# A change to a kernel

A Trainium2 kernel in Tile for eight cores. Each change is traced through the code before it is run; then its result is given, and at the end why.

## The inputs

From the reference program:

~~~python
kernel_name = 'mk_decoder_preln_d1_seqx_r8_06e241'
~~~

The reference program's inputs, by name, type and shape, before any split over the cores:

~~~text
x: bfloat16 [32, 64, 256]
ctx_1024: bfloat16 [32, 64, 128]
L0_attn_Wq: bfloat16 [256, 2048]
L0_attn_Wk: bfloat16 [256, 2048]
L0_attn_Wv: bfloat16 [256, 2048]
L0_attn_Ww: bfloat16 [256, 2048]
L0_attn_cq: bfloat16 [2048, 4]
L0_attn_ck: bfloat16 [2048, 4]
L0_attn_cv: bfloat16 [2048, 4]
L0_attn_Wf1: bfloat16 [256, 128]
L0_attn_Wf2: bfloat16 [128, 2048]
L0_attn_Wb: bfloat16 [256, 16]
L0_attn_Wg1: bfloat16 [256, 128]
L0_attn_Wg2: bfloat16 [128, 2048]
L0_attn_bg2: bfloat16 [2048]
L0_attn_norm_w: bfloat16 [128]
L0_attn_Wo: bfloat16 [2048, 256]
L0_xattn_Wq: bfloat16 [256, 2048]
L0_xattn_Wk: bfloat16 [128, 2048]
L0_xattn_Wv: bfloat16 [128, 2048]
L0_xattn_Wo: bfloat16 [2048, 256]
L0_xattn_gq: bfloat16 [128]
L0_xattn_gk: bfloat16 [128]
L0_ffn_gate_w: bfloat16 [8, 256]
L0_ffn_expert_w: bfloat16 [8, 256, 256]
L0_ffn_expert_b: bfloat16 [8, 256]
~~~

## The kernel

This version passes the check below.

~~~python
from contextlib import ExitStack
import ml_dtypes
import numpy as np
from concourse import mybir
import concourse.bass as bass
from concourse.kernels.custom_comms.mesh import tile_mesh_allgather_device
BF = mybir.dt.bfloat16
F16 = mybir.dt.float16
F32 = mybir.dt.float32
F32R = mybir.dt.float32r
U16 = mybir.dt.uint16
ACT = mybir.ActivationFunctionType
ALU = mybir.AluOpType
AX = mybir.AxisListType
CAP = 1.0e30
SCALE = 128 ** -0.5
def input_shard_spec():
    c = ("core_a", "core_b", "hbm")
    return {"x": (c, None, None), "ctx_1024": (c, None, None)}
def _consts():
    idx = np.arange(128)
    b, s = idx // 64, idx % 64
    ch = s // 32
    same = (b[:, None] == b[None, :]) & (ch[:, None] == ch[None, :])
    ident = np.eye(128)
    m1 = np.where(same, np.where(idx[:, None] <= idx[None, :], 0.5, -0.5), 0.0)
    rb, rh, rs = idx // 64, (idx % 64) // 32, idx % 32
    base = np.where(
        b[:, None] == rb[None, :],
        np.where(s[:, None] >= 32, -0.5, np.where(s[:, None] > rs[None, :], -1.0, 0.0)),
        0.0,
    )
    sel = (b[:, None] == rb[None, :]) & (s[:, None] == rs[None, :])
    mask1 = (same & (idx[:, None] <= idx[None, :])) * 1.0
    ch_, cb_ = idx // 64, (idx % 64) // 32
    mask2 = ((rh[:, None] == ch_[None, :]) & (rb[:, None] == cb_[None, :])) * 1.0
    a = (rh[None, :] == 0) * 1.0
    cat = np.concatenate(
        [ident, m1, base * a, base * (1 - a), sel * a, sel * (1 - a), np.ones((128, 128))], axis=1
    ).astype(ml_dtypes.bfloat16)
    f = np.concatenate([np.eye(128), mask1 * SCALE, mask2 * SCALE], axis=1).astype(np.float32)
    pm = np.concatenate([np.tile(mask1, (1, 4)), np.tile(mask2, (1, 2))], axis=1).astype(np.uint16)
    return cat, pm, f
def kernel(tc, ins, outs):
    nc = tc.nc
    V, S, G, T = nc.vector, nc.scalar, nc.gpsimd, nc.tensor
    out = outs[0]
    cat, pm, fc = _consts()
    cat_d = nc.inline_tensor(cat, name="kc_cat")
    pm_d = nc.inline_tensor(pm, name="kc_pm")
    fc_d = nc.inline_tensor(fc, name="kc_f")
    with ExitStack() as st:
        cp = st.enter_context(tc.tile_pool(name="const", bufs=1))
        wp = st.enter_context(tc.tile_pool(name="work", bufs=2))
        psA = st.enter_context(tc.tile_pool(name="psA", bufs=2, space=bass.MemoryType.PSUM))
        psB = st.enter_context(tc.tile_pool(name="psB", bufs=2, space=bass.MemoryType.PSUM))
        psC = st.enter_context(tc.tile_pool(name="psC", bufs=3, space=bass.MemoryType.PSUM))
        ps2 = st.enter_context(tc.tile_pool(name="ps2", bufs=1, space=bass.MemoryType.PSUM))
        def mkpt(pool, tag):
            def f(name, dt=F32):
                n = 512 if dt in (F32, F32R) else 1024
                return pool.tile([128, n], dt, tag=tag, name=name + tag)
            return f
        ptA, ptB, ptC = mkpt(psA, "A"), mkpt(psB, "B"), mkpt(psC, "C")
        pts = (ptA, ptB)
        def merge(*gens):
            gens = list(gens)
            while gens:
                for g in list(gens):
                    try:
                        next(g)
                    except StopIteration:
                        gens.remove(g)
                yield
        def run(*gens):
            gens = [list(g) if isinstance(g, tuple) else [g, 1] for g in gens]
            while gens:
                for g in list(gens):
                    for _ in range(g[1]):
                        try:
                            next(g[0])
                        except StopIteration:
                            gens.remove(g)
                            break
        def P(shape, dt, name, tag=None):
            return cp.tile(shape, dt, name=name, tag=tag or name)
        def W(shape, dt, name, tag=None):
            return wp.tile(shape, dt, name=name, tag=tag or name)
        def W3(shape, dt, name, tag=None):
            return wp.tile(shape, dt, name=name, tag=tag or name, bufs=2)
        def W4(shape, dt, name):
            return wp.tile(shape, dt, name=name, tag=name, bufs=3)
        last_ln = [None]
        last_T = {}
        def act(o, i, f, **kw):
            ins_ = S.activation(o, i, f, **kw)
            if f in (ACT.Exp, ACT.Tanh, ACT.Silu):
                tc.add_manual_dep(ins_.ins, last_ln[0].ins.name,
                                  mybir.DependencyInfo(mybir.DependencyClass.NoSync, mybir.DependencyReason.DATA), reason="table order")
            if f == ACT.Silu:
                last_ln[0] = ins_
            return ins_
        mhalf = P([128, 8], F32, "mhalf")
        G.memset(mhalf[:], -0.5)
        S.preload_act_table_set("softplus")
        xs = P([128, 2, 256], BF, "xs")
        nc.sync.dma_start(out=xs[:], in_=ins["x"][:, :, :].rearrange("b s d -> (b s) d").rearrange("(a p) d -> p a d", p=128))
        cst = P([128, 896], BF, "cst")
        nc.scalar.dma_start(out=cst[:], in_=cat_d[:, :])
        ident, m1, m2a, m2b, sela, selb, ones = [cst[:, i * 128:(i + 1) * 128] for i in range(7)]
        def ld2(key, n, name):
            t = P([128, 2, n], BF, name)
            nc.sync.dma_start(out=t[:], in_=ins[key][:, :].rearrange("(a p) n -> p a n", p=128))
            return t
        wf1 = ld2("L0_attn_Wf1", 128, "wf1")
        wf2 = W([128, 2048], BF, "wf2", "ex")
        nc.sync.dma_start(out=wf2[:], in_=ins["L0_attn_Wf2"][:, :])
        cr = W([16, 3, 512], BF, "cr", "E")
        for i, k in enumerate(("cv", "ck", "cq")):
            nc.scalar.dma_start(out=cr[:, i, :], in_=ins["L0_attn_" + k][:, :].rearrange("(h p) i -> h (p i)", p=128))
        br = P([16, 128], BF, "br")
        nc.scalar.dma_start(out=br[:], in_=ins["L0_attn_bg2"][:].rearrange("(h p) -> h p", p=128))
        wq = [{k: W([128, 2, 512], BF, "W" + k) for k in "wkqv"} for _ in range(4)]
        def loadW(r):
            for k in "wkqv":
                nc.sync.dma_start(out=wq[r][k][:], in_=ins["L0_attn_W" + k][:, r * 512:(r + 1) * 512].rearrange("(a p) n -> p a n", p=128))
        wg1 = ld2("L0_attn_Wg1", 128, "wg1")
        wb = ld2("L0_attn_Wb", 16, "wb")
        loadW(0)
        cx = P([128, 2, 128], BF, "cx")
        nc.sync.dma_start(out=cx[:], in_=ins["ctx_1024"][:, :, :].rearrange("b s d -> (b s) d").rearrange("(a p) d -> p a d", p=128))
        xwk = P([128, 2048], BF, "xwk")
        xwv = P([128, 2048], BF, "xwv")
        nc.sync.dma_start(out=xwk[:], in_=ins["L0_xattn_Wk"][:, :])
        wg2 = [W([128, 512], BF, "wg2") for _ in range(4)]
        def loadg(r):
            nc.sync.dma_start(out=wg2[r][:], in_=ins["L0_attn_Wg2"][:, r * 512:(r + 1) * 512])
        loadg(0)
        fcs = P([128, 384], F32, "fcs")
        nc.sync.dma_start(out=fcs[:], in_=fc_d[:, :])
        eyef, mk1, mk2 = fcs[:, 0:128], fcs[:, 128:256], fcs[:, 256:384]
        vr = P([3, 128], BF, "vr")
        for i, k in enumerate(("L0_attn_norm_w", "L0_xattn_gq", "L0_xattn_gk")):
            nc.sync.dma_start(out=vr[i:i + 1, :], in_=ins[k][:].rearrange("(a p) -> a p", a=1))
        pmk = P([128, 768], U16, "pmk")
        nc.sync.dma_start(out=pmk[:], in_=pm_d[:, :])
        loadW(1)
        loadg(1)
        wo = P([128, 16, 256], BF, "wo")
        nc.sync.dma_start(out=wo[:], in_=ins["L0_attn_Wo"][:, :].rearrange("(h p) n -> p h n", p=128))
        nc.sync.dma_start(out=xwv[:], in_=ins["L0_xattn_Wv"][:, :])
        xwq = [W([128, 2, 512], BF, "xwq", "W" + k) for k in "wkqv"]
        raw = P([128, 2, 16, 128], F16, "raw")
        l = P([128, 2, 2048], F16, "l")
        xwo = [P([128, 8, 256], BF, "xwo%d" % i, ("xwk", None)[i]) for i in range(2)]
        eb = P([8, 256], BF, "eb")
        gw8 = P([8, 256], BF, "gw8")
        def late_loads(r):
            if r == 1:
                for i in range(2):
                    nc.sync.dma_start(out=xwo[i][:], in_=ins["L0_xattn_Wo"][i * 1024:(i + 1) * 1024, :].rearrange("(h p) n -> p h n", p=128))
                nc.sync.dma_start(out=eb[:], in_=ins["L0_ffn_expert_b"][:, :])
                nc.sync.dma_start(out=gw8[:], in_=ins["L0_ffn_gate_w"][:, :])
            if r in (1, 2):
                loadW(r + 1)
                loadg(r + 1)
            if r == 3:
                for c in range(4):
                    nc.sync.dma_start(out=xwq[c][:], in_=ins["L0_xattn_Wq"][:, c * 512:(c + 1) * 512].rearrange("(a p) n -> p a n", p=128))
        one = P([128, 1], F32, "one")
        V.memset(one[:], 1.0)
        def layernorm(src, dst, a, tag):
            s6 = W([128, 6], F32, "s6" + tag)
            mv = W([128, 2], F32, "mv" + tag)
            V.bn_stats(s6[:], src)
            V.bn_aggr(mv[:], s6[:])
            V.tensor_scalar(mv[:, 1:2], mv[:, 1:2], 1e-5, None, op0=ALU.add)
            yield
            G.tensor_tensor(mv[:, 1:2], mv[:, 1:2], mhalf[:, 0:1], op=ALU.pow)
            V.tensor_scalar(dst, src, mv[:, 0:1], mv[:, 1:2], op0=ALU.subtract, op1=ALU.mult)
        def keep_warm(src, n, pt=ptC):
            p = pt("warm")
            for _ in range(n):
                T.matmul(p[:], id16[:], src, start=True, stop=True)
        def transpose_tok(hn, d, a):
            p = pts[a]("ptr", F16)
            for k in range(2):
                T.transpose(p[:, k * 128:(k + 1) * 128], hn[:, k * 128:(k + 1) * 128], id16[:])
            V.tensor_copy(d[:, :, a * 128:(a + 1) * 128], p[:, 0:256].rearrange("p (k t) -> p k t", k=2))
        id16 = P([128, 128], F16, "id16")
        V.tensor_copy(id16[:], ident)
        hT = P([128, 2, 256], F16, "hT")
        def ln1(a):
            hn = W([128, 256], F16, "hn")
            yield from layernorm(xs[:, a, :], hn[:], a, "1")
            transpose_tok(hn, hT, a)
        for _ in merge(ln1(0), ln1(1)):
            pass
        def rank1(w, name):
            p = ptC("pr" + name)
            for k in range(2):
                T.matmul(p[:, 0:256], w[:, k, :], hT[:, k, :], start=(k == 0), stop=(k == 1))
            d = P([128, 256], F16, name)
            V.tensor_copy(d[:], p[:, 0:256])
            return d
        f1T = rank1(wf1, "f1T")
        for c in range(4):
            for a in range(2):
                sl = slice(c * 512, (c + 1) * 512)
                p = pts[a]("pz")
                T.matmul(p[:], f1T[:, a * 128:(a + 1) * 128], wf2[:, sl], start=True, stop=True)
                last_ln[0] = S.activation(l[:, a, sl], p[:], ACT.Softplus, scale=-1.0)
        cw = {}
        for i, k in enumerate(("cv", "ck", "cq")):
            p = ptC("pcw", BF)
            v = cr[:, i, :].rearrange("h (p i) -> h i p", i=4)
            for j in range(4):
                T.transpose(p[:, j * 16:(j + 1) * 16], v[:, j, :], ident[0:16, 0:16])
            cw[k] = P([128, 16, 4], BF, "cw" + k)
            V.tensor_scalar(cw[k][:], p[:, 0:64].rearrange("p (i h) -> p h i", i=4), 0.5, None, op0=ALU.mult)
        pv_ = ptC("pvec", BF)
        T.transpose(pv_[:, 0:16], br[:], ident[0:16, 0:16])
        T.transpose(pv_[:, 16:19], vr[:], ident[0:3, 0:3])
        bgh = P([128, 16], F32, "bgh")
        V.tensor_scalar(bgh[:], pv_[:, 0:16], 0.5, None, op0=ALU.mult)
        nrm = P([128, 4], F32, "nrm")
        V.tensor_copy(nrm[:, 0:3], pv_[:, 16:19])
        V.tensor_scalar(nrm[:, 3:4], nrm[:, 1:2], nrm[:, 2:3], SCALE, op0=ALU.mult, op1=ALU.mult)
        nw, gqk = nrm[:, 0:1], nrm[:, 3:4]
        g1T = rank1(wg1, "g1T")
        pb = ptC("pb")
        for a in range(2):
            for k in range(2):
                T.matmul(pb[:, a * 16:(a + 1) * 16], hT[:, k, a * 128:(a + 1) * 128], wb[:, k, :], start=(k == 0), stop=(k == 1))
        beta = P([128, 2, 16], F32, "beta")
        bv = beta[:].rearrange("p a h -> p (a h)")
        act(bv, pb[:, 0:32], ACT.Tanh, scale=0.5)
        V.tensor_scalar(bv, bv, 0.5, 0.5, op0=ALU.mult, op1=ALU.add)
        pads = []
        for i in range(4):
            t = P([128, 2, 4, 68], F16, f"pad{i}")
            V.memset(t[:], 0.0)
            pads.append(t)
        npad = [0]
        c1 = P([128, 2, 16], F32, "c1")
        c1b = P([128, 2, 16], F16, "c1b")
        c2 = P([128, 2, 8], F32, "c2")
        rd = {}
        CW = {"w": "cv", "v": "cv", "q": "cq", "k": "ck"}
        def conv_round(r):
            qk = {k: W3([128, 4, 256], F16, "c" + k) for k in "wkqv"}
            gT = W3([128, 4, 256], F16, "gT")
            sub = {k: W3([128, 2, 4, 2, 32], F16, "sub" + k) for k in "wkv"}
            tk = {k: (W3([128, 4, 2, 128], F16, "t" + k), W3([128, 2, 2, 128], F16, "u" + k)) for k in "wv"}
            rd[r] = (qk, gT, sub, tk)
            hs = slice(r * 4, r * 4 + 4)
            rn = W([128, 2, 4], F32, "rn")
            diags = {}
            def mkdiag(hp, k):
                h0 = r * 4 + hp * 2
                d = diags[hp, k] = W([128, 8, 128], BF, "dg" + k)
                G.affine_select(
                    d[:], cw[k][:, h0:h0 + 2, :].rearrange("p h i -> p (h i)").unsqueeze(2).to_broadcast([128, 8, 128]),
                    pattern=[[0, 8], [-1, 128]], compare_op=ALU.is_equal, fill=0.0, base=0, channel_multiplier=1)
            def proj(hp, k):
                p = ptC("pp")
                for j in range(2):
                    for kk in range(2):
                        T.matmul(p[:, j * 256:(j + 1) * 256], wq[r][k][:, kk, (hp * 2 + j) * 128:(hp * 2 + j + 1) * 128], hT[:, kk, :],
                                 start=(kk == 0), stop=(kk == 1))
                pad = pads[npad[0] % 4]
                npad[0] += 1
                src = p[:].rearrange("p (j b t) -> p j b t", j=2, b=4)
                if r == 0 or k == "q":
                    V.tensor_copy(pad[:, :, :, 4:68], src)
                else:
                    S.activation(pad[:, :, :, 4:68], src, ACT.Copy)
                return pad
            def taps(hp, k, pad):
                pc = ptC("pc")
                for j in range(2):
                    for i in range(4):
                        T.matmul(pc[:, j * 256:(j + 1) * 256], diags[hp, CW[k]][:, j * 4 + i, :], pad[:, j, :, 1 + i:65 + i],
                                 start=(i == 0), stop=(i == 3))
                qv = qk[k][:, hp * 2:hp * 2 + 2, :].rearrange("p h t -> p (h t)")
                if r == 0:
                    act(qv, pc[:], ACT.Silu, scale=2.0)
                else:
                    th = W([128, 512], F32, "th")
                    act(th[:], pc[:], ACT.Tanh)
                    V.scalar_tensor_tensor(qv, th[:], 1.0, pc[:], op0=ALU.add, op1=ALU.mult)
                if k in sub:
                    G.tensor_copy(sub[k][:, hp], qk[k][:, hp * 2:hp * 2 + 2, :].rearrange("p j (b t) -> p b j t", b=4)[:, :, :, 0:32])
                if k in tk:
                    nc.sync.dma_start_transpose(tk[k][0][:, hp * 2:hp * 2 + 2].rearrange("p j a c -> p (j a) c"),
                                                qk[k][:, hp * 2:hp * 2 + 2, :].rearrange("p j t -> p (j t)"))
                    nc.sync.dma_start_transpose(tk[k][1][:, hp], sub[k][:, hp].rearrange("p b j t -> p (b j t)"))
            def ssq(hp):
                w2 = W([128, 2, 256], BF, "w2")
                V.tensor_tensor(w2[:], qk["w"][:, hp * 2:hp * 2 + 2, :], qk["w"][:, hp * 2:hp * 2 + 2, :], op=ALU.mult)
                pss = ptC("pss")
                for a in range(2):
                    for j in range(2):
                        c = a * 2 + j
                        T.matmul(pss[:, c:c + 1], w2[:, j, a * 128:(a + 1) * 128], ones[:, 0:1], start=True, stop=True)
                V.tensor_scalar(rn[:, :, hp * 2:hp * 2 + 2], pss[:, 0:4].rearrange("p (a j) -> p a j", a=2), 1e-6, None, op0=ALU.add)
            def gate(hp):
                p = ptC("pg")
                for j in range(2):
                    T.matmul(p[:, j * 256:(j + 1) * 256], wg2[r][:, (hp * 2 + j) * 128:(hp * 2 + j + 1) * 128], g1T[:], start=True, stop=True)
                for j in range(2):
                    h = r * 4 + hp * 2 + j
                    act(gT[:, hp * 2 + j, :], p[:, j * 256:(j + 1) * 256], ACT.Tanh, scale=0.5, bias=bgh[:, h:h + 1])
                gv = gT[:, hp * 2:hp * 2 + 2, :].rearrange("p h t -> p (h t)")
                G.tensor_scalar(gv, gv, 0.5, 0.5, op0=ALU.mult, op1=ALU.add)
            units = [(hp, k) for hp in range(2) for k in "wkqv"]
            prev = None
            for n, (hp, k) in enumerate(units):
                if k == "w":
                    for kk in ("cv", "ck", "cq"):
                        mkdiag(hp, kk)
                pad = proj(hp, k)
                if prev is not None:
                    taps(*prev)
                    if prev[1] == "k":
                        ssq(prev[0])
                prev = (hp, k, pad)
                if n == 1:
                    late_loads(r)
                yield
            taps(*prev)
            yield
            rv = rn[:].rearrange("p a h -> p (a h)")
            G.tensor_tensor(rv, rv, mhalf[:, 0:8], op=ALU.pow)
            G.tensor_tensor(c1[:, :, hs], rn[:], beta[:, :, hs], op=ALU.mult)
            G.tensor_copy(c1b[:, :, hs], c1[:, :, hs])
            gate(0)
            yield
            pc2 = ptC("pc2")
            cpair = c1b[:, :, hs].rearrange("p a (g j) -> p a g j", j=2)
            T.matmul(pc2[:, 0:4], sela, cpair[:, :, :, 0], start=True, stop=False)
            T.matmul(pc2[:, 0:4], selb, cpair[:, :, :, 1], start=False, stop=True)
            V.tensor_copy(c2[:, :, r * 2:r * 2 + 2], pc2[:, 0:4].rearrange("p (a g) -> p a g", a=2))
            gate(1)
            yield
        zp = []
        for i in range(2):
            a2 = P([128, 4, 128], F32R, f"a2m{i}")
            r2 = P([128, 4, 128], F16, f"r2m{i}")
            r1 = P([128, 4, 128], F16, f"r1m{i}")
            V.memset(a2[:].bitcast(F32), 0.0)
            V.memset(r2[:], 0.0)
            V.memset(r1[:], 0.0)
            zp.append((a2, r2, r1))
        mk2x = P([128, 4, 2, 32], F32, "mk2x")
        for g in range(2):
            V.tensor_copy(mk2x[:, 2 * g:2 * g + 2], mk2.rearrange("p (j b t) -> p j b t", j=2, b=2))
        acc1 = ps2.tile([128, 2, 256], F32, name="acc1", tag="acc")
        for a in range(2):
            T.matmul(acc1[:, a, :], ident, xs[:, a, :], start=(a == 0), stop=(a == 1), skip_group_check=True)
        nz = [0]
        def half2(ap):
            return ap.rearrange("p g (b t) -> p g b t", b=2)[:, :, :, 32:64]
        def attn_group(r, a):
            qk, gT, sub, tk = rd[r]
            pt = pts[a]
            h0 = r * 4
            hs = slice(h0, h0 + 4)
            sl = slice(h0 * 128, (h0 + 4) * 128)
            tok = slice(a * 128, (a + 1) * 128)
            a2m, r2m, r1m = zp[a]
            def pair0(k, g):
                return sub[k][:, g, 2 * a:2 * a + 2].rearrange("p b j t -> p (b j t)")
            lh = l[:, a, sl].rearrange("p (g j m) -> p g j m", g=2, j=2)
            px = pt("px")
            T.matmul(px[:], m1, l[:, a, sl], start=True, stop=True)
            px2 = pt("px2")
            T.matmul(px2[:, 0:256], m2a, lh[:, :, 0, :], start=True, stop=False)
            T.matmul(px2[:, 0:256], m2b, lh[:, :, 1, :], start=False, stop=True)
            yield
            for g in range(2):
                T.matmul(px2[:, 256 + g * 128:384 + g * 128], pair0("k", g), half2(qk["q"][:, 2 * g:2 * g + 2, tok]), start=True, stop=True,
                         skip_group_check=True)
            pA = pt("pA")
            for h in range(4):
                T.matmul(pA[:, h * 128:(h + 1) * 128], qk["k"][:, h, tok], qk["q"][:, h, tok], start=True, stop=True)
            A1 = W([128, 512], F32R, "A1")
            V.tensor_tensor(A1[:].rearrange("p (h t) -> p h t", h=4), pA[:].rearrange("p (h t) -> p h t", h=4),
                            mk1.unsqueeze(1).to_broadcast([128, 4, 128]), op=ALU.mult)
            V.tensor_tensor(half2(a2m[:]), px2[:, 256:512].rearrange("p (g b t) -> p g b t", g=4, b=2),
                            mk2x[:], op=ALU.mult)
            ex = W([128, 2, 512], F32, "ex")
            act(ex[:, 0, :], px[:], ACT.Exp)
            ex2 = W([128, 256], F32, "ex2")
            act(ex2[:], px2[:, 0:256], ACT.Exp)
            act(ex[:, 1, :], px[:], ACT.Exp, scale=-1.0)
            G.tensor_scalar(ex[:, 1, :], ex[:, 1, :], CAP, None, op0=ALU.min)
            yield
            E = W([128, 768], F32R, "E")
            V.tensor_scalar(ex[:, 0, :], ex[:, 0, :], CAP, None, op0=ALU.min)
            for h in range(4):
                V.scalar_tensor_tensor(E[:, h * 128:(h + 1) * 128], ex[:, 0, h * 128:(h + 1) * 128], c1[:, a, h0 + h:h0 + h + 1],
                                       tk["w"][0][:, h, a], op0=ALU.mult, op1=ALU.mult)
            for g in range(2):
                V.scalar_tensor_tensor(E[:, 512 + g * 128:640 + g * 128], ex2[:, g * 128:(g + 1) * 128], c2[:, a, r * 2 + g:r * 2 + g + 1],
                                       tk["w"][1][:, g, a], op0=ALU.mult, op1=ALU.mult)
            yield
            pS = pt("pS")
            for h in range(4):
                o = pS[:, h * 128:(h + 1) * 128]
                T.matmul(o, A1[:, h * 128:(h + 1) * 128], E[:, h * 128:(h + 1) * 128], start=True, stop=False)
                T.matmul(o, a2m[:, h, :], E[:, 512 + (h // 2) * 128:640 + (h // 2) * 128], start=False, stop=True)
            sc = W([128, 4, 128], F32, "sc")
            mx = W([128, 4], F32, "mx")
            for h in range(4):
                V.tensor_tensor_reduce(sc[:, h, :], ex[:, 1, h * 128:(h + 1) * 128], pS[:, h * 128:(h + 1) * 128], 1.0, -3.0e38,
                                       ALU.mult, ALU.max, mx[:, h:h + 1])
            yield
            V.tensor_scalar(mx[:], mx[:], -1.0, None, op0=ALU.mult)
            sm = W([128, 4], F32, "sm")
            aw = W([128, 4, 128], F16, "aw")
            for h in range(4):
                act(aw[:, h, :], sc[:, h, :], ACT.Exp, bias=mx[:, h:h + 1], accum_out=sm[:, h:h + 1])
            yield
            ET = W([128, 768], F32R, "ET")
            for lo, hi in ((0, 512), (512, 768)):
                pET = pt("pET")
                for c in range(lo, hi, 128):
                    T.transpose(pET[:, c - lo:c - lo + 128], E[:, c:c + 128].bitcast(F32), eyef)
                S.activation(ET[:, lo:hi], pET[:, 0:hi - lo], ACT.Copy)
            yield
            Pt = W([128, 512], F32R, "Pt")
            V.tensor_tensor(Pt[:], ex[:, 1, :], aw[:].rearrange("p h t -> p (h t)"), op=ALU.mult)
            pPT = pt("pPT")
            for h in range(4):
                T.transpose(pPT[:, h * 128:(h + 1) * 128], Pt[:, h * 128:(h + 1) * 128].bitcast(F32), eyef)
            PT = W([128, 4, 128], F32R, "PT")
            S.activation(PT[:].rearrange("p h t -> p (h t)"), pPT[:], ACT.Copy)
            yield
            pR = pt("pR")
            for h in range(4):
                T.matmul(pR[:, h * 128:(h + 1) * 128], ET[:, h * 128:(h + 1) * 128], PT[:, h, :], start=True, stop=True)
            pR2 = pt("pR2")
            for g in range(2):
                T.matmul(pR2[:, g * 128:(g + 1) * 128], ET[:, 512 + g * 128:640 + g * 128], half2(PT[:, 2 * g:2 * g + 2, :]), start=True, stop=True)
            V.copy_predicated(r1m[:].rearrange("p h t -> p (h t)"), pmk[:, 0:512], pR[:])
            V.tensor_tensor(half2(r2m[:]), pR2[:, 0:256].rearrange("p (g b t) -> p g b t", g=4, b=2),
                            pmk[:, 512:768].rearrange("p (g b t) -> p g b t", g=4, b=2), op=ALU.mult)
            yield
            pO = pt("pO")
            for h in range(4):
                o = pO[:, h * 128:(h + 1) * 128]
                T.matmul(o, r1m[:, h, :], tk["v"][0][:, h, a], start=True, stop=False)
                T.matmul(o, r2m[:, h, :], tk["v"][1][:, h // 2, a], start=False, stop=True)
            ss = W([128, 8], F32, "ss")
            for h in range(4):
                S.activation(W([128, 128], BF, "sqj")[:], pO[:, h * 128:(h + 1) * 128], ACT.Square, accum_out=ss[:, h:h + 1])
            yield
            G.tensor_tensor(ss[:, 4:8], sm[:], sm[:], op=ALU.mult)
            G.tensor_scalar(ss[:, 4:8], ss[:, 4:8], 1e-5, None, op0=ALU.mult)
            V.scalar_tensor_tensor(ss[:, 0:4], ss[:, 0:4], 1.0 / 128, ss[:, 4:8], op0=ALU.mult, op1=ALU.add)
            G.tensor_tensor(ss[:, 0:4], ss[:, 0:4], mhalf[:, 0:4], op=ALU.pow)
            og = W([128, 4, 128], F16, "og")
            V.tensor_tensor(og[:], pO[:].rearrange("p (h d) -> p h d", h=4), ss[:, 0:4].unsqueeze(2).to_broadcast([128, 4, 128]), op=ALU.mult)
            yield
            pOT = pt("pOT", F16)
            for h in range(4):
                T.transpose(pOT[:, h * 128:(h + 1) * 128], og[:, h, :], id16[:])
            oT = last_T["o"] = W([128, 4, 128], F16, "oT")
            V.scalar_tensor_tensor(oT[:], pOT[:, 0:512].rearrange("p (h t) -> p h t", h=4), nw, gT[:, :, tok], op0=ALU.mult, op1=ALU.mult)
            for h in range(4):
                T.matmul(acc1[:, a, :], oT[:, h, :], wo[:, h0 + h, :], start=False, stop=(r == 3 and h == 3),
                         skip_group_check=True)
        kx = P([128, 16, 256], F16, "kx")
        vT = P([128, 16, 256], F16, "vT", "vx")
        cT = P([128, 256], BF, "cT")
        kr = P([128, 2, 16], F32, "kr")
        def key_sums():
            pcx = ptB("pcx", BF)
            for a in range(2):
                T.transpose(pcx[:, a * 128:(a + 1) * 128], cx[:, a, :], ident)
            V.tensor_copy(cT[:], pcx[:, 0:256])
            for c in range(4):
                for a in range(2):
                    p = ptB("pkx")
                    T.matmul(p[:], cT[:, a * 128:(a + 1) * 128], xwk[:, c * 512:(c + 1) * 512], start=True, stop=True)
                    S.activation(raw[:, a, c * 4:c * 4 + 4].rearrange("p h d -> p (h d)"), p[:], ACT.Copy)
                    for h in range(c * 4, c * 4 + 4):
                        V.tensor_tensor_reduce(W([128, 128], BF, "kj")[:], raw[:, a, h], raw[:, a, h], 1.0 / 128, 1e-5, ALU.mult, ALU.add, kr[:, a, h:h + 1])
                    if c % 2:
                        krs = kr[:, a, (c - 1) * 4:(c + 1) * 4]
                        G.tensor_tensor(krs, krs, mhalf[:, 0:8], op=ALU.pow)
                    yield
        def keys():
            for c in range(4):
                for a in range(2):
                    kn = raw[:, a, c * 4:c * 4 + 4]
                    V.tensor_tensor(kn, kn, kr[:, a, c * 4:c * 4 + 4].unsqueeze(2).to_broadcast([128, 4, 128]), op=ALU.mult)
                    pk = ptC("pkT", F16)
                    for h in range(4):
                        T.transpose(pk[:, h * 128:(h + 1) * 128], kn[:, h, :], id16[:])
                    S.activation(kx[:, c * 4:c * 4 + 4, a * 128:(a + 1) * 128], pk[:, 0:512].rearrange("p (h t) -> p h t", h=4), ACT.Copy, scale=gqk)
                    if a:
                        yield
        gwT = P([128, 2, 8], F32, "gwT")
        def values():
            for h in range(0, 16, 2):
                p = ptC("pvT")
                for j in range(2):
                    T.matmul(p[:, j * 256:(j + 1) * 256], xwv[:, (h + j) * 128:(h + j + 1) * 128], cT[:], start=True, stop=True)
                S.activation(vT[:, h:h + 2, :].rearrange("p h s -> p (h s)"), p[:], ACT.Copy)
                if h % 4:
                    yield
        vw = []
        def value_out(half):
            tags = (["dgcv", "dgck", "dgcq"] * 2 + ["Wk", "Wv"])[half * 4:half * 4 + 4]
            for b in range(4):
                t = W([128, 4, 256], F16, "vw", tags[b])
                vw.append(t)
                for g in range(0, 4, 2):
                    p = ptC("pvw")
                    for i in range(2):
                        for j in range(2):
                            h = (half * 4 + g + i) * 2 + j
                            T.matmul(p[64 * j:64 * j + 64, i * 256:(i + 1) * 256], vT[:, h, b * 64:(b + 1) * 64], xwo[h // 8][:, h % 8, :], start=True, stop=True)
                    o = t[:, g:g + 2, :].rearrange("p g n -> p (g n)")
                    if g and not half and b < 2:
                        V.tensor_copy(o, p[:])
                    else:
                        S.activation(o, p[:], ACT.Copy)
                if b % 2:
                    yield
        ew = P([128, 8, 2, 256], BF, "ew", "l")
        def load_late():
            pgw = ptC("pgw", BF)
            for k in range(2):
                T.transpose(pgw[:, k * 8:(k + 1) * 8], gw8[:, k * 128:(k + 1) * 128], ident[0:8, 0:8])
            V.tensor_copy(gwT[:].rearrange("p k e -> p (k e)"), pgw[:, 0:16])
            nc.sync.dma_start(out=ew[:], in_=ins["L0_ffn_expert_w"][:, :, :].rearrange("e (a p) n -> p e a n", p=128))
            yield
        h2T = [P([128, 2, 128], F16, f"h2T{a}") for a in range(2)]
        qx = [None, None]
        rq = P([128, 2, 16], F32, "rq")
        def ln2(a):
            hn2 = W([128, 256], F16, "hn2", "hn")
            yield from layernorm(acc1[:, a, :], hn2[:], a, "2")
            p = pts[a]("ptr2", F16)
            for k in range(2):
                T.transpose(p[:, k * 128:(k + 1) * 128], hn2[:, k * 128:(k + 1) * 128], id16[:])
            V.tensor_copy(h2T[a][:], p[:, 0:256].rearrange("p (k t) -> p k t", k=2))
            yield
        def qx_half(hh, a):
            h0 = hh * 8
            q2s = []
            for hq in range(2):
                p = ptC("pqx")
                for j in range(4):
                    h = h0 + hq * 4 + j
                    for k in range(2):
                        T.matmul(p[:, j * 128:(j + 1) * 128], xwq[h // 4][:, k, (h % 4) * 128:(h % 4) * 128 + 128], h2T[a][:, k, :], start=(k == 0), stop=(k == 1))
                qv = qx[a][:, h0 + hq * 4:h0 + hq * 4 + 4, :]
                S.activation(qv.rearrange("p h t -> p (h t)"), p[:], ACT.Copy)
                q2 = W([128, 4, 128], BF, "q2", "sq")
                if hh:
                    S.activation(q2[:].rearrange("p h t -> p (h t)"), p[:], ACT.Square)
                else:
                    V.tensor_tensor(q2[:], qv, qv, op=ALU.mult)
                q2s.append(q2)
                yield
            pq1 = pts[a]("pq1")
            for c in range(8):
                T.matmul(pq1[:, c:c + 1], q2s[c // 4][:, c % 4, :], ones[:, 0:1], start=True, stop=True)
            rqs = rq[:, a, h0:h0 + 8]
            V.tensor_scalar(rqs, pq1[:, 0:8], 1.0 / 128, 1e-5, op0=ALU.mult, op1=ALU.add)
            G.tensor_tensor(rqs, rqs, mhalf[:, 0:8], op=ALU.pow)
            done.add(("rq", hh, a))
            yield
        def xunit(hh, a):
            h0 = hh * 8
            pt = pts[a] if hh == 0 else ptC
            p = pts[a]("psx")
            for b in range(2):
                for h in range(8):
                    T.matmul(p[64 * b:64 * b + 64, h * 64:(h + 1) * 64], qx[a][:, h0 + h, b * 64:b * 64 + 64],
                             kx[:, h0 + h, (2 * a + b) * 64:(2 * a + b) * 64 + 64], start=True, stop=True)
            pv3 = p[:].rearrange("p (h s) -> p h s", h=8)
            mx = W4([128, 8], F32, "mxx")
            V.tensor_reduce(mx[:], pv3, axis=AX.X, op=ALU.max)
            done.add(("psx", hh, a))
            yield
            rqs = rq[:, a, h0:h0 + 8]
            ax = W3([128, 8, 64], F16, "ax", "ck")
            sm = W4([128, 8], F32, "smx")
            if hh == 0 or a == 0:
                s3 = W3([128, 8, 64], F32, "s3", "cw")
                V.tensor_tensor(s3[:], pv3, mx[:].unsqueeze(2).to_broadcast([128, 8, 64]), op=ALU.subtract)
                V.tensor_tensor(s3[:], s3[:], rqs.unsqueeze(2).to_broadcast([128, 8, 64]), op=ALU.mult)
                act(ax[:], s3[:], ACT.Exp)
                yield
                if hh == 0:
                    yield from until(("rq", 1, 0), ("rq", 1, 1))
                V.tensor_reduce(sm[:], ax[:], axis=AX.X, op=ALU.add)
            else:
                G.tensor_tensor(mx[:], mx[:], rqs, op=ALU.mult)
                G.tensor_scalar(mx[:], mx[:], -1.0, None, op0=ALU.mult)
                for h in range(8):
                    act(ax[:, h, :], pv3[:, h, :], ACT.Exp, scale=rqs[:, h:h + 1], bias=mx[:, h:h + 1], accum_out=sm[:, h:h + 1])
                yield
            V.reciprocal(sm[:], sm[:])
            V.tensor_tensor(ax[:], ax[:], sm[:].unsqueeze(2).to_broadcast([128, 8, 64]), op=ALU.mult)
            yield
            if hh == 0:
                yield from until(("psx", 1, 0), ("psx", 1, 1))
            elif a == 0:
                yield from until(("x", 1))
            else:
                yield from until(("acc", 0), ("acc", 1))
                keep_warm(last_T["x"][:].rearrange("p h t -> p (h t)"), 5, pts[1])
            pT = pt("pxT", F16)
            for g in range(4):
                T.transpose(pT[:, g * 128:(g + 1) * 128], ax[:, 2 * g:2 * g + 2, :].rearrange("p h s -> p (h s)"), id16[:])
            aT = W3([128, 4, 128], F16, "aT", "cq")
            V.tensor_copy(aT[:].rearrange("p g t -> p (g t)"), pT[:, 0:512])
            if hh and a == 0:
                keep_warm(last_T["x"][:].rearrange("p h t -> p (h t)"), 4, pts[1])
            last_T["x"] = aT
            yield from until(("vw", hh))
            yield
            for g in range(4):
                for b in range(2):
                    T.matmul(acc1[64 * b:64 * b + 64, a, :], aT[:, g, b * 64:(b + 1) * 64], vw[hh * 4 + 2 * a + b][:, g, :], start=False, stop=(hh == 1 and g == 3),
                             skip_group_check=True)
            done.add(("acc", a))
        def chain(*gens):
            for g in gens:
                yield from g
        def until(*keys):
            while not done.issuperset(keys):
                yield
        def mark(key, gen, later=0):
            while True:
                if later:
                    with tc.high_priority(offset=-later):
                        more = next(gen, done)
                else:
                    more = next(gen, done)
                if more is done:
                    break
                yield
            done.add(key)
        done = set()
        def xstream(a):
            qx[a] = W([128, 16, 128], F16, "qx", "ex")
            yield from ln2(a)
            yield from qx_half(0, a)
            done.add(("q", a))
            yield from until("keys")
            yield from merge(xunit(0, a), chain(qx_half(1, a), xunit(1, a)))
        h3T = P([128, 2, 2, 128], F16, "h3T")
        fin = [P([128, 256], BF, "fin%d" % a) for a in range(2)]
        def ffn(a):
            pt = pts[a]
            h3 = W([128, 256], F32, "h3", "A1")
            yield from layernorm(acc1[:, a, :], h3[:], a, "3")
            done.add(("h3", a))
            yield
            p = pt("p3")
            for k in range(2):
                T.transpose(p[:, k * 128:(k + 1) * 128], h3[:, k * 128:(k + 1) * 128], eyef)
            if a:
                keep_warm(last_T["x"][:].rearrange("p h t -> p (h t)"), 3, pts[0])
            h3f = W([128, 2, 128], F32, "h3f", "PT")
            V.tensor_copy(h3f[:].rearrange("p k t -> p (k t)"), p[:, 0:256])
            S.activation(h3T[:, a].rearrange("p k t -> p (k t)"), p[:, 0:256], ACT.Copy)
            pl = pt("pl")[:, 0:8]
            for k in range(2):
                T.matmul(pl, h3f[:, k, :], gwT[:, k, :], start=(k == 0), stop=(k == 1))
            pys_ = []
            def py():
                pys = (pt if len(pys_) == 3 or (a and len(pys_) == 1) else ptC)("py")
                e2 = len(pys_)
                for k in range(2):
                    T.matmul(pys[:], h3T[:, a, k, :], ew[:, 2 * e2:2 * e2 + 2, k, :], start=(k == 0), stop=(k == 1))
                pys_.append(pys)
            if a == 0:
                yield
                yield
            py()
            py()
            if a:
                yield from until(("h3", 0))
            for e2 in range(4):
                yield
                if e2 and e2 < 3:
                    py()
                pys = pys_[e2]
                if e2 == 0:
                    m8 = W([128, 8], F32, "m8")
                    V.max(m8[:], pl)
                    hm = W([128, 1], F32, "hm")
                    V.tensor_scalar(hm[:], m8[:, 0:1], m8[:, 1:2], -0.5, op0=ALU.add, op1=ALU.mult)
                    tg = W([128, 8], F32, "tg")
                    act(tg[:], pl, ACT.Tanh, bias=hm[:])
                    gt = W([128, 8], F32, "gt")
                    V.tensor_scalar(gt[:], pl, m8[:, 1:2], 0.5, op0=ALU.is_ge, op1=ALU.mult)
                    V.scalar_tensor_tensor(gt[:], tg[:], 1.0, gt[:], op0=ALU.add, op1=ALU.mult)
                for j in range(2):
                    e = e2 * 2 + j
                    ye = wp.tile([128, 256], F16, name="ye", tag="ye", bufs=4)
                    if (e2 + a) % 2:
                        V.tensor_scalar(ye[:], pys[:, j * 256:(j + 1) * 256], gt[:, e:e + 1], None, op0=ALU.mult)
                    else:
                        S.activation(ye[:], pys[:, j * 256:(j + 1) * 256], ACT.Copy, scale=gt[:, e:e + 1])
                    T.matmul(acc1[:, a, :], id16[:], ye[:], start=False, stop=False, skip_group_check=True)
                if e2 == 1:
                    pgt = pt("pgt")[:, 0:128]
                    T.transpose(pgt[0:8, :], gt[:], eyef)
                    gtT = W([8, 128], F16, "gtT")
                    V.tensor_copy(gtT[:], pgt[0:8, :])
                    T.matmul(acc1[:, a, :], gtT[:], eb[:], start=False, stop=False, skip_group_check=True)
            yield
            S.activation(fin[a][:], acc1[:, a, :], ACT.Copy)
        run(conv_round(0), mark("sums", key_sums(), 100))
        def stream(a):
            for r in range(4):
                yield from until(*(["conv%d" % r] if r else []))
                yield from attn_group(r, a)
            done.add(("attn", a))
            yield from xstream(a)
            if a:
                keep_warm(last_T["x"][:].rearrange("p h t -> p (h t)"), 3)
            done.add(("x", a))
            yield from ffn(a)
        run(stream(1), stream(0),
            chain(mark("conv1", conv_round(1)), mark("conv2", conv_round(2)), mark("conv3", conv_round(3)), mark("keys", keys(), 150), mark("values", values(), 150), mark(("vw", 0), value_out(0), 150), load_late(), until(("psx", 1, 0), ("psx", 1, 1)), mark(("vw", 1), value_out(1), 20)))
        of = out[:, :, :].rearrange("b s d -> (b s) d").rearrange("(r a p) d -> a p r d", a=2, p=128)
        for a in (1, 0):
            every = P([128, 8, 256], BF, "every%d" % a, ("kx", "vx")[a])
            tile_mesh_allgather_device(tc, every[:], fin[a][:], "R p f -> S p R f", replica_groups=[list(range(8))], stream="gather%d" % a)
            nc.sync.dma_start(out=of[a], in_=every[:])
~~~

## The check

Each version is built for the chip and then run in the instruction-level simulator with its race detector on. The run must end, and the outputs must be finite and agree with the reference within bounds. A version can fail by a data race, a semaphore race, a deadlock, NaN or inf, wrong values, a read of memory that it has not written, or a refusal by the build. The simulator fills memory that was never written with NaN and refuses most reads of bytes that still belong to an earlier tile. Tile gives a tile its slot at its first write; tiles of one tag take their slots in the order in which the code first writes them, while other ready work may be reordered; a deadlock over slots is found when the kernel is built.

## Change 1, to the kernel above

~~~diff
--- before.py
+++ after.py
@@ -601,8 +601,7 @@
                     yield from until(("rq", 1, 0), ("rq", 1, 1))
                 V.tensor_reduce(sm[:], ax[:], axis=AX.X, op=ALU.add)
             else:
-                G.tensor_tensor(mx[:], mx[:], rqs, op=ALU.mult)
-                G.tensor_scalar(mx[:], mx[:], -1.0, None, op0=ALU.mult)
+                G.scalar_tensor_tensor(mx[:], mx[:], -1.0, rqs, op0=ALU.mult, op1=ALU.mult)
                 for h in range(8):
                     act(ax[:, h, :], pv3[:, h, :], ACT.Exp, scale=rqs[:, h:h + 1], bias=mx[:, h:h + 1], accum_out=sm[:, h:h + 1])
                 yield
~~~

### Trace

1. The diff has one hunk, in `xunit`, in the branch taken when `hh == 1 and a == 1`. Two GpSimd instructions, `G.tensor_tensor(mx[:], mx[:], rqs, op=ALU.mult)` and `G.tensor_scalar(mx[:], mx[:], -1.0, None, op0=ALU.mult)`, become one `G.scalar_tensor_tensor(mx[:], mx[:], -1.0, rqs, op0=ALU.mult, op1=ALU.mult)`. It touches `mx` (tag "mxx", [128, 8] F32, three slots) and reads `rqs = rq[:, a, h0:h0 + 8]`, [128, 8] F32. No PSUM bank, tag, pool or shape changes.

2. Arithmetic. The old pair gave mx*rq, then its negation. The new form, by the argument order used elsewhere (`V.scalar_tensor_tensor(ss[:, 0:4], ss[:, 0:4], 1.0 / 128, ss[:, 4:8], op0=ALU.mult, op1=ALU.add)`: out, in0, scalar, in1), gives (mx * -1.0) * rq. Negation is exact in fp32, so both forms give the same bits. For mx = 3.0 and rq = 0.5 each gives -1.5. The bias in `act(..., scale=rqs[:, h:h + 1], bias=mx[:, h:h + 1], ...)` stays -max*rq, and the exponent is rq*(s - max), at most zero up to rounding.

3. Operands in memory. `mx` is from `W4`, which uses `wp`, an SBUF pool. `rq` is from `P`, also SBUF. So GpSimd's lack of PSUM access is not hit. `pv3` is PSUM but is read only by ScalarE here and by the earlier VectorE `V.tensor_reduce(mx[:], pv3, ...)`. Shapes are [128, 8] for in0, in1 and out, with all dtypes F32.

4. Is `scalar_tensor_tensor` an instruction that GpSimd accepts? Every GpSimd instruction printed in the passing code is one of `memset`, `tensor_tensor`, `tensor_scalar`, `tensor_copy`, `affine_select`. All uses of `scalar_tensor_tensor` are on `V`: in `taps`, for `E`, for `ss`, for `oT`, in `ffn`. One of them stands between GpSimd operations: `G.tensor_scalar(ss[:, 4:8], ...)`, then `V.scalar_tensor_tensor(ss[:, 0:4], ss[:, 0:4], 1.0 / 128, ss[:, 4:8], ...)`, then `G.tensor_tensor(ss[:, 0:4], ..., op=ALU.pow)`. All three have small SBUF operands, yet the middle one crosses to VectorE and back. That is a hint that the fused form is not available on GpSimd, though it is not proof.

5. What the documentation states about the op. The Trainium skill's VectorE page lists `scalar_tensor_tensor` among the instructions whose SBUF start partitions the compiler back end compares, as a Vector instruction. The GPSIMD page describes `tensor_tensor`, `iota`, `memset`, `tensor_copy`, reductions and gathers, and never `scalar_tensor_tensor`. The Trainium skill does not say whether GpSimd has that opcode. The start-partition comparison itself closes: `mx` and `rq` both start at partition 0, and -1.0 is an immediate.

6. Ordering. Writers before the new read: `mx` by VectorE's `V.tensor_reduce`, `rq[:, 1, 8:16]` by `G.tensor_tensor(rqs, rqs, mhalf[:, 0:8], op=ALU.pow)` in `qx_half(1, 1)`. `chain(qx_half(1, a), xunit(1, a))` traces that write first, so the tracked read-after-write covers it. The removed pair held a same-engine dependency through `mx`; with one instruction it vanishes. In-place output equals in0 exactly, element for element, as in the old `tensor_tensor`. The following eight `act` calls read `mx` after the only writer. Nothing is unordered.

7. Slots. "mxx" has `bufs=3`, and four `xunit` calls write it. The first writes and last readers are the same instructions apart from the merged pair, so releases keep their order. A deadlock over slots would need a new wait, and there is none. The engine load falls by one Pool instruction.

8. Uninitialised reads: `mx` is fully written, [128, 8], by the reduce over 8 heads; `rqs` covers 8 columns written by the `tensor_scalar` and the pow. No NaN enters.

9. Weighing. Values, memory, ordering and slots all agree with the earlier version. What remains is legality of the fused op on GpSimd. The printed kernel splits every such product on that engine into `tensor_tensor` and `tensor_scalar`, and hands the fused form to VectorE even within a GpSimd chain. The likeliest failure is therefore a build refusal of `scalar_tensor_tensor` on the Pool engine, certain on every schedule if it applies. Should the builder accept it, the result would match, with the `bias=mx[:, h:h + 1]` read closed by the tracked write. The forecast leans to refusal, with real uncertainty.

Verdict before the run: the build refuses it (chance of passing: 41 in 100).

### Result

The version was refused by the build.

~~~text
ValueError: I-2668: Engine Pool is invalid for TensorScalarPtr instruction. Must be DVE. A scalar_tensor_tensor runs only on the Vector engine (DVE), and the compiler refuses the program. Use nc.vector.scalar_tensor_tensor
~~~

## Trying a fix

Step 4 suspected this fault and step 9 forecast it: message I-2668 says Engine Pool is invalid for a TensorScalarPtr instruction, so the added `G.scalar_tensor_tensor(mx[:], mx[:], -1.0, rqs, ...)` must go to the Vector engine. Every other `scalar_tensor_tensor` printed is already on `V`, so only this line needs mending.

~~~diff
--- before.py
+++ after.py
@@ -602,5 +602,5 @@
                 V.tensor_reduce(sm[:], ax[:], axis=AX.X, op=ALU.add)
             else:
-                G.scalar_tensor_tensor(mx[:], mx[:], -1.0, rqs, op0=ALU.mult, op1=ALU.mult)
+                V.scalar_tensor_tensor(mx[:], mx[:], -1.0, rqs, op0=ALU.mult, op1=ALU.mult)
                 for h in range(8):
                     act(ax[:, h, :], pv3[:, h, :], ACT.Exp, scale=rqs[:, h:h + 1], bias=mx[:, h:h + 1], accum_out=sm[:, h:h + 1])
~~~

The fused product keeps its form and moves to the engine that the message names. `mx` and `rqs` are SBUF operands starting at partition 0, so the operands are legal and the values are the same bits. The new risk is a cross-engine wait: `rqs` comes from a GpSimd `pow`, and VectorE must wait for it. That write is traced earlier and tracked, and it depends only on earlier VectorE work, so no cycle arises. No slot or space total changes. Chance of passing: 95 in 100.

The patched version passed the check.

The run confirms that the build takes the fused product on VectorE and that the outputs agree; the patched version was not run on a chip. The patch cures the fault and keeps the fusion, but gives up its place on GpSimd. The forecast's "it depends only on earlier VectorE work" is false: the `pow` also reads `mhalf`, written by `G.memset`, and the VectorE `tensor_scalar` before it reads TensorE's `pq1`.

## Why change 1 failed

The rule that decides the case comes from the message: `scalar_tensor_tensor` is accepted on one engine only, whatever its operands, shapes and arithmetic. Before the change these lines were protected because the product was split into `tensor_tensor` and `tensor_scalar`, two forms that the passing kernel also issues on `G` for `ss[:, 4:8]`.

On a chip. The build refuses this version, so no program exists and nothing reaches a chip.

The trace in hindsight. The forecast was right. Step 4 decided it: its list of five kinds of GpSimd instruction and its finding that the printed uses of the fused op are all on `V` both hold on recount. Steps 4 and 5 argued from usage and from the documentation, and left engine legality open; the message settles that doubt. The value, ordering and slot findings of steps 2, 6 and 7 could not be run for the fused form on GpSimd. The patched version ran it on VectorE and passed, which agrees with step 2; its order between engines differs from the one that step 6 traced. Step 6 also calls the fused instruction the only writer of `mx`, which is false: `V.tensor_reduce` writes it first, as the same step says. The eight `act` calls follow both writers, so nothing turns on it.

To carry over. When a change fuses instructions on GpSimd into `scalar_tensor_tensor`, check that the engine accepts the fused op before checking its arithmetic: the build takes it on the Vector engine only.
